# A change to a kernel

A Trainium2 kernel in Tile. Each change is traced through the code before it is run; then its result is given, and at the end why.

## The inputs

From the reference program:

~~~python
kernel_name = 'mk_adj_preln_d2_adj_64_726b22'
def setup_inputs(seed: int = 0):
    np.random.seed(seed)
    _w = jnp.asarray
    def _rec_inputs():
        import jax
        import jax.numpy as jnp
        _gk = jax.random.key(seed)
        x = -0.000929 + 1 * jax.random.normal(jax.random.fold_in(_gk, 1), (4096, 64), jnp.float32)
        _a = jax.random.bernoulli(jax.random.fold_in(_gk, 2), 0.0078125, (4096, 4096))
        _a = jnp.logical_or(_a, jnp.eye(4096, dtype=bool))
        _af = _a.astype(jnp.float32)
        _af = _af * jax.random.uniform(jax.random.fold_in(_gk, 3), (4096, 4096), jnp.float32, 0.05, 1)
        adj = _af
        return x, adj
    x, adj = _rec_inputs()
    def _L0_gnn_setup():
        import jax, jax.numpy as jnp
        import numpy as np
        HOP = 2
        N = 16384
        HIDDEN = 64
        key = jax.random.key(seed)
        k1, k2, k3 = jax.random.split(key, 3)
        user_embs = jax.random.normal(k1, (N, HIDDEN), dtype=jnp.float32)
        adj = jax.random.uniform(k2, (N, N), dtype=jnp.float32)
        limit = float(np.sqrt(6.0 / (2 * HIDDEN + HIDDEN)))
        W = jax.random.uniform(k3, (HOP, 2 * HIDDEN, HIDDEN), dtype=jnp.float32, minval=-limit, maxval=limit)
        return {'user_embs': user_embs, 'adj': adj, 'W': W}
    _L0_gnn_all = _L0_gnn_setup()
    _L0_gnn_in = {k: v for k, v in _L0_gnn_all.items() if k in ('W', )}
    del _L0_gnn_all
    def _L1_gnn_setup():
        import jax, jax.numpy as jnp
        import numpy as np
        N, D_IN, D_OUT = (8192, 64, 64)
        MAX_NEIGH = 100
        DECAY = 0.5
        key = jax.random.key(seed)
        k1, k2, k3, k4 = jax.random.split(key, 4)
        stdv = 1.0 / np.sqrt(D_OUT)
        inputs = {'input': jax.random.normal(k1, (N, D_IN), dtype=jnp.float32), 'adj': jax.random.randint(k2, (N, N), 0, 2).astype(jnp.float32), 'weight': jax.random.uniform(k3, (D_IN, D_OUT), minval=-stdv, maxval=stdv, dtype=jnp.float32), 'bias': jax.random.uniform(k4, (D_OUT,), minval=-stdv, maxval=stdv, dtype=jnp.float32)}
        return inputs
    _L1_gnn_all = _L1_gnn_setup()
    _L1_gnn_in = {k: v for k, v in _L1_gnn_all.items() if k in ('weight', 'bias', )}
    del _L1_gnn_all
    return {
        "x": x,
        "adj": adj,
        "L0_gnn_W": _L0_gnn_in["W"],
        "L1_gnn_weight": _L1_gnn_in["weight"],
        "L1_gnn_bias": _L1_gnn_in["bias"],
    }
~~~

## The kernel

This version passes the check below.

~~~python
from contextlib import ExitStack
from functools import partial
import concourse.bass as bass
import concourse.tile as tile
from concourse import mybir
from concourse._compat import with_exitstack
F32 = mybir.dt.float32
BF16 = mybir.dt.bfloat16
F32R = mybir.dt.float32r
U32 = mybir.dt.uint32
U16 = mybir.dt.uint16
U8 = mybir.dt.uint8
I8 = mybir.dt.int8
AF = mybir.ActivationFunctionType
ALU = mybir.AluOpType
AX = mybir.AxisListType
P = 128
K = 100
LOW = 138
SCALE = float(2 ** (LOW - K))
LN2 = 0.6931471805599453
EPS = 1e-5
FLAG = 128
FULL = 127
ZERO = FLAG + FULL - 1 - K
ONE = float(2**23)
@with_exitstack
def gnn_kernel(
    ctx: ExitStack,
    tc: tile.TileContext,
    x: bass.AP,
    adjA: bass.AP,
    weights: bass.AP,
    out: bass.AP,
):
    nc = tc.nc
    D = x.shape[-1]
    N = out.shape[0]
    HOPS = 2
    NB = N // P
    CB = 8
    NCH = NB // CB
    CW = CB * P
    C = 512
    NC = CW // C
    TC = C // P
    RING = 6
    MARGIN = 9
    HB = NB // 2
    assert K + HB <= FULL
    ctx.enter_context(tc.manual_schedule())
    cpool = ctx.enter_context(tc.tile_pool(name="cpool", bufs=1))
    tpool = ctx.enter_context(tc.tile_pool(name="tpool", bufs=5))
    spool = ctx.enter_context(tc.tile_pool(name="spool", bufs=2))
    pacc = ctx.enter_context(tc.tile_pool(name="pacc", bufs=2, space=bass.MemoryType.PSUM))
    plow = ctx.enter_context(tc.tile_pool(name="plow", bufs=2, space=bass.MemoryType.PSUM))
    pone = ctx.enter_context(tc.tile_pool(name="pone", bufs=1, space=bass.MemoryType.PSUM))
    def place(shape, dtype, tag, name):
        return cpool.tile(shape, dtype, tag=tag, name=name)
    code = [[place([P, CB, CW], U8, f"code{g}{J}", "codes") for J in range(NCH)] for g in range(NCH)]
    hxs = [place([P, CB, 2 * D], F32, f"hx{q}", "hx") for q in range(NCH)]
    at = lambda b: hxs[b // CB][:, b % CB, :]
    code_at = lambda g, b: code[g][b // CB][:, b % CB, :]
    pre1 = cpool.tile([P, NB, D], F32, name="pre1")
    after = cpool.tile([P, 2, N], U8, name="after")
    ring = [place([P, 2, CW], F32, f"ring{k}", "ring") for k in range(RING // 2)]
    mbuf = place([P, 2, 2, CW], U8, "mbuf", "mbuf")
    cnt = place([P, 2, 2, C], U16, "cnt", "cnt")
    places = [[v, 10**6, -1] for v in ring]
    for J in range(NCH):
        for j in range(NB // CB):
            v = code[J][j].rearrange("p b i -> p (b i)").bitcast(F32)
            v = v.rearrange("p (s i) -> p s i", i=CW)
            places.append([v, J * NB // 2 + (NB - CB * (j + 1)) // 2, -1])
    cnts = [[cnt[:, i, h] for h in range(2)] for i in range(2)]
    ov = out.rearrange("(p b) d -> p b d", b=NB)
    chunk = lambda q: slice(q * CB, (q + 1) * CB)
    flat = lambda ap: ap.rearrange("p b d -> p (b d)")
    def tmp(shape=None, dtype=F32, name="tmp"):
        return tpool.tile(shape or [P, C], dtype, tag="tmp", name=name)
    def one(name="one"):
        return pone.tile([P, C], F32, tag="one", name=name)
    def sums_of(name):
        return (
            pacc.tile([P, NC, C], F32, tag="acc", name=name),
            plow.tile([P, C], F32, tag="low", name=name + "_low"),
        )
    def two(name="two"):
        return pone.tile([P, C], F32, tag="two", name=name)
    def load_x(q):
        nc.sync.dma_start(pre1[:, chunk(q), :], x[q])
    wb = cpool.tile([P, HOPS * 2 + 2, D], F32, name="wb")
    wa = wb[:, HOPS * 2, :]
    bias_b = wb[:, HOPS * 2 + 1, :]
    wz = cpool.tile([P, 2, HOPS, 2, D], F32, name="wz")
    w0 = wb[:, 0, :]
    def load_weights():
        nc.sync.dma_start(wb, weights)
        for h in range(2):
            rows = slice(h * D, (h + 1) * D)
            nc.gpsimd.tensor_copy(
                wz[rows, h], wb[rows, : HOPS * 2].rearrange("p (k a) e -> p k a e", a=2)
            )
        nc.gpsimd.tensor_copy(both_w[:, 1, :].rearrange("p (h e) -> p h e", h=2), wz[:, :, 1, 1, :])
    warm = spool.tile([P, 1], F32, tag="warm", name="warm")
    nc.vector.memset(warm, 0.0)
    nc.scalar.activation(warm, warm, AF.Square)
    nc.vector.memset(wz, 0.0)
    diff = tmp([P, P], name="diff")
    nc.gpsimd.iota(
        diff, pattern=[[1, P]], base=0, channel_multiplier=-1,
        allow_small_or_imprecise_dtypes=True,
    )
    both_w = cpool.tile([P, 2, P], F32, name="both_w")
    ident = both_w[:, 0, :]
    nc.vector.tensor_scalar(ident, diff, 0.0, None, op0=ALU.is_equal)
    tri = cpool.tile([P, P], BF16, name="tri")
    nc.vector.tensor_scalar(tri, diff, 0.0, -1.0, op0=ALU.is_lt, op1=ALU.mult)
    off = cpool.tile([P, 1], F32, name="off")
    nc.vector.tensor_scalar(off, diff[:, P - 1 : P], float(2 * FULL), None, op0=ALU.mult)
    zero = cpool.tile([P, 1], F32, name="zero")
    nc.vector.memset(zero, -(ZERO + LOW) * LN2 - 5e-5)
    half = cpool.tile([P, CB], F32, name="half")
    nc.vector.memset(half, -0.5)
    def ln_relu(dst, src, scale=1.0):
        nb = src.shape[1]
        wide = lambda ap: ap[:, :, None].to_broadcast([P, nb, D])
        s1 = spool.tile([P, CB], F32, tag="s1", name="s1")[:, :nb]
        s2 = spool.tile([P, CB], F32, tag="s2", name="s2")[:, :nb]
        xc = tmp([P, CB, D], name="xc")[:, :nb]
        sq = tmp([P, CB, D], name="sq")[:, :nb]
        nc.vector.tensor_reduce(s1, src, axis=AX.X, op=ALU.add)
        nc.vector.scalar_tensor_tensor(xc, wide(s1), -1.0 / D, src, op0=ALU.mult, op1=ALU.add)
        nc.scalar.activation(sq, xc, AF.Square)
        yield
        nc.vector.tensor_reduce(s2, sq, axis=AX.X, op=ALU.add)
        nc.vector.tensor_scalar(s2, s2, scale**-2 / D, scale**-2 * EPS, op0=ALU.mult, op1=ALU.add)
        nc.gpsimd.tensor_tensor(s2, s2, half[:, :nb], op=ALU.pow)
        yield
        dst = xc if dst is None else dst
        nc.vector.scalar_tensor_tensor(dst, xc, 0.0, wide(s2), op0=ALU.max, op1=ALU.mult)
        return dst
    by_t = lambda ap: ap.rearrange("q (u p v) -> q u v p", u=2, v=2)
    def paired(po, terms):
        for n, (w, v) in enumerate(terms):
            for c in range(NC):
                nc.tensor.matmul(
                    po[c * D : (c + 1) * D, :], w(c), v(c),
                    start=n == 0, stop=n == len(terms) - 1,
                )
    def x1_of(po, I, terms):
        paired(po, terms + [(lambda c: wz[:, c, 0, 1], lambda c: flat(pre1[:, chunk(I), :]))])
        x1T = tmp(name="x1T")
        nc.scalar.activation(x1T, po, AF.Tanh)
        return x1T
    as_nodes = lambda ap: ap.rearrange("p (c t) e -> p t c e", c=NC)
    def mark_on_act(I, b, a):
        for r in range(2):
            m = code_at(I, b - r)
            sign = m.bitcast(I8)
            nc.scalar.activation(sign, a[:, r], AF.Sign)
            nc.scalar.activation(m, sign, AF.Square, scale=float((FLAG - 1 + 0.25) ** 0.5))
    def count_pair(I, b, a, marked):
        cnt = cnts[I % 2][b // HB]
        marks = [code_at(I, b - r) for r in range(2)]
        if not marked:
            m = mbuf[:, b // 2 % 2]
            nc.vector.tensor_scalar(
                m, a, 0.0, float(FLAG - 1), op0=ALU.not_equal, op1=ALU.mult
            )
            marks = [m[:, r] for r in range(2)]
        for r in range(2):
            q = code_at(I, b - r).bitcast(U16)
            if (b - r) % HB == HB - 1:
                nc.vector.tensor_scalar(
                    q, marks[r].bitcast(U16), float(FULL * 257), None, op0=ALU.add
                )
            else:
                nc.vector.tensor_tensor(q, marks[r].bitcast(U16), cnt, op=ALU.add)
            nc.vector.tensor_scalar(cnt, q, 0x7F7F, None, op0=ALU.bitwise_and)
    fused = lambda I, b: b < CB * I
    def agg_pair(acc, src, a, first, last):
        for c in range(NC):
            nc.tensor.matmul(
                acc[c * D : (c + 1) * D, :], src, a[:, c * C : (c + 1) * C],
                start=first, stop=last,
            )
    steps = []
    def step():
        while steps:
            try:
                next(steps[0])
                return
            except StopIteration:
                steps.pop(0)
    def features_T(I):
        pt = (two if I % 2 else one)(name="ph")
        for t in range(TC):
            for c in range(NC):
                nc.tensor.matmul(
                    pt[c * D : (c + 1) * D, t * P : (t + 1) * P],
                    hxs[I][:, c * TC + t, :D], ident, start=True, stop=True, skip_group_check=True,
                )
        nc.scalar.copy(
            by_t(flat(pre1[:, chunk(I), :])), pt.rearrange("q (u v p) -> q u v p", u=2, v=2)
        )
    def totals(I, both, tot):
        nc.vector.tensor_tensor(both.bitcast(U16), cnts[I % 2][0], cnts[I % 2][1], op=ALU.add)
        nc.scalar.copy(tot, both)
    def set_after(I, tot, banks):
        cols = slice(I * CW, (I + 1) * CW)
        for c, pb in enumerate(banks):
            nc.tensor.matmul(pb, tri, tot[:, c * C : (c + 1) * C], start=True, stop=True)
        for c, pb in enumerate(banks):
            nc.vector.tensor_scalar(
                after[:, 1, cols][:, c * C : (c + 1) * C], pb, off, float(K), op0=ALU.add, op1=ALU.min
            )
        early = after[:, 0, cols]
        nc.vector.tensor_scalar(
            early.bitcast(U16), cnts[I % 2][1], -1.0, float(FULL * 257), op0=ALU.mult, op1=ALU.add
        )
        nc.vector.tensor_tensor(
            early.bitcast(U16), early.bitcast(U16), after[:, 1, cols].bitcast(U16), op=ALU.add
        )
        nc.vector.tensor_scalar(early, early, float(K), None, op0=ALU.min)
    def x1_and_share(I, x1T, Fx):
        banks = [one(name="pt"), two(name="pt")]
        v = by_t(x1T)
        for h, pt in enumerate(banks):
            pt = pt.rearrange("p (t w q) -> p t w q", t=2, w=2)
            if Fx is not None:
                f = by_t(Fx)
                for t in range(2):
                    nc.tensor.matmul(
                        pt[:, t, 1, :].rearrange("p (c e) -> p c e", c=NC), f[:, h, t, :], wz[:, :, 1, 0, :],
                        start=t == 0, stop=False, skip_group_check=True,
                    )
            for t in range(2):
                nc.tensor.matmul(
                    pt[:, t, :, :], v[:, h, t, :], both_w,
                    start=Fx is None and t == 0, stop=True, skip_group_check=True,
                )
        return banks
    def halves_of(banks, w):
        for h, pt in enumerate(banks):
            yield h, pt.rearrange("p (t w c e) -> p t w c e", t=2, w=2, c=NC)[:, :, w]
    def take(dst, banks, w):
        for h, pt in halves_of(banks, w):
            nc.scalar.copy(as_nodes(dst)[:, 2 * h : 2 * h + 2], pt)
    def finish_row(I, acc, held):
        if I:
            T = [tmp(name="T") for _ in range(NC)]
            for c in range(NC):
                nc.scalar.copy(T[c][:D], acc[0][:D, c, :])
                nc.scalar.copy(T[c][D:], acc[1][c * D : (c + 1) * D])
            Fx = tmp(name="Fx")
            for c in range(NC):
                nc.scalar.copy(Fx[c * D : (c + 1) * D], acc[0][D:, c, :])
            terms = [(lambda c: w0, lambda c: T[c])]
        else:
            S = tmp(name="S")
            nc.scalar.copy(S, acc[1])
            Fx = None
            terms = [(lambda c: wz[:, c, 0, 0], lambda c: S)]
        tot = tmp([P, CW], BF16, name="tot")
        totals(I, tmp([P, CW], U8, name="both"), tot)
        yield
        x1T = x1_of(one(name="po"), I, terms)
        yield
        banks = x1_and_share(I, x1T, Fx)
        take(hxs[I][:, :, D:], banks, 0)
        if I == 0:
            yield
            own = [v for k in sorted(held) for v in held[k]]
            for n, (b, a) in enumerate(own):
                agg_pair(acc[0][:, 0, :], at(b)[:, D:], a, n == 0, n == len(own) - 1)
            held.clear()
            G = tmp(name="G")
            nc.scalar.copy(G, acc[0][:, 0, :])
            yield
            g = by_t(G)
            for h, pt in halves_of(banks, 1):
                for t in range(2):
                    nc.tensor.matmul(
                        pt[:, t], g[:, h, t, :], wz[:, :, 1, 0, :],
                        start=False, stop=True, skip_group_check=True,
                    )
        take(pre1[:, chunk(I), :], banks, 1)
        yield
        set_after(I, tot, [one(name="pb"), two(name="pb")])
        all_settle(I)
    settled = []
    def all_settle(I):
        settled.extend((J, I, s) for J in range(NCH) for s in (0, 4))
        settled.sort(key=lambda v: (-v[0], v[1], v[2]))
    def settle(at=0):
        J, g, s = settled.pop(at)
        q = code[g][J][:, s : s + 4, :].bitcast(U16)
        a = after[:, CB * J // HB, g * CW : (g + 1) * CW].bitcast(U16)
        nc.vector.tensor_tensor(
            q, q, a[:, None, :].to_broadcast([P, 4, CW // 2]), op=ALU.subtract
        )
    def sweep1():
        b0 = NB - 2
        load_x(NCH - 1)
        first = ln_relu(hxs[-1][:, CB - 2 :, :D], pre1[:, b0:, :])
        pairs = [(I, b) for I in range(NCH) for b in range(NB - 1, 0, -2)]
        tiles = []
        held = {}
        def load(upto, done):
            while len(tiles) < min(upto, len(pairs)):
                k = len(tiles)
                I, b = pairs[k]
                free = [v for v in places if k + MARGIN <= v[1] and v[2] < done and v[2] not in held]
                if not free:
                    assert k > done
                    return
                place = min(free, key=lambda v: v[2])
                place[2] = k
                a = place[0]
                n = NB - 1 - b
                if k == 0:
                    for r in range(2):
                        nc.sync.dma_start(a[:, r, :], adjA[I, n + r])
                else:
                    nc.sync.dma_start(a, adjA[I, n : n + 2].rearrange("r p i -> p r i"))
                tiles.append(a)
        marked = set()
        for k, (I, b) in enumerate(pairs):
            n = k % (NB // 2)
            if n == 0:
                acc = sums_of("acc")
            if k == 0:
                load(1, 0)
                load_x(2)
                load(2, 0)
                load_x(1)
                load(3, 0)
                load_x(0)
            if k == 9:
                load_weights()
            load(k + 5, k)
            if k == 0:
                next(first)
                next(first)
                rest = ln_relu(hxs[-1][:, : CB - 2, :D], pre1[:, NB - CB : b0, :])
                next(rest)
                for _ in first:
                    pass
                next(rest)
                more = ln_relu(hxs[2][:, :, :D], pre1[:, chunk(2), :])
                for _ in rest:
                    pass
                next(more)
                steps.append(more)
            if k in (2, 5):
                q = 1 - k // 3
                steps.append(ln_relu(hxs[q][:, :, :D], pre1[:, chunk(q), :]))
            a = tiles[k]
            count_pair(I, b, a, k in marked)
            for r in range(2):
                g = b - r
                if fused(I, g):
                    for c in range(NC):
                        nc.tensor.matmul(
                            acc[0][:, c, :], at(g), a[:, r, c * C : (c + 1) * C],
                            start=g == CB * I - 1, stop=g == 0,
                        )
                else:
                    agg_pair(acc[1], at(g)[:, :D], a[:, r], g == NB - 1, g == CB * I)
                if I == 0 and g < CB:
                    held.setdefault(k, []).append((g, a[:, r]))
            step()
            if k in (4, 6, 9, 13):
                features_T({4: 3, 6: 2, 9: 1, 13: 0}[k])
            j = k + (2 if k < NB // 2 - 2 else 3)
            if j < len(tiles):
                m = j % (NB // 2)
                if m % 2 == 1 and m >= 3 if j < NB // 2 else m % 3 == 2 and m > 3:
                    mark_on_act(*pairs[j], tiles[j])
                    marked.add(j)
            if I > 1 and n % 5 == 4:
                settle()
            if n == NB // 2 - 1 and I < NCH - 1:
                steps.append(finish_row(I, acc, held))
                step()
        while steps:
            step()
        return acc
    clock = {"PE": 0.0, "DVE": 0.0, "ACT": 0.0, "POOL": 0.0, "DMA": 0.0}
    def use(engine, us, after=0.0):
        clock[engine] = max(clock[engine], after) + us
        return clock[engine]
    def finish_last(acc):
        I = NCH - 1
        bytes_ = mbuf.rearrange("p a r i -> p (a r i)")
        tot = bytes_[:, 2 * CW :].bitcast(BF16)
        totals(I, bytes_[:, :CW], tot)
        S = tmp(name="S")
        nc.scalar.copy(S, acc[1])
        F = [tmp(name="F") for _ in range(NC)]
        for c in range(NC):
            nc.scalar.copy(F[c], acc[0][:, c, :])
        Fx = tmp(name="Fx")
        for c in range(NC):
            nc.scalar.copy(Fx[c * D : (c + 1) * D], acc[0][D:, c, :])
        use("ACT", 2.8, 0.2)
        yield
        po = one(name="po")
        x1T = x1_of(
            po, I, [(lambda c: wz[:, c, 0, 0], lambda c: S), (lambda c: wz[:, 0, 0, 0], lambda c: F[c])]
        )
        use("ACT", 0.65, use("PE", 2.3) + 0.2)
        yield
        banks = x1_and_share(I, x1T, Fx)
        take(hxs[I][:, :, D:], banks, 0)
        take(pre1[:, chunk(I), :], banks, 1)
        use("ACT", 1.5, use("PE", 2.8) + 0.2)
        yield
        set_after(I, tot, [one(name="pb"), two(name="pb")])
        feats[2] = place([P, CB, 2 * D], F32R, "cnt", "feat")
        use("DVE", 2.9, use("PE", 0.5) + 0.2)
        all_settle(I)
        space(feats[2].rearrange("p b d -> p (b d)"), clock["DVE"], 2)
    def finish_x2(I, acc):
        h = chunk(I)
        S = tmp(name="S")
        nc.scalar.copy(S, acc)
        xres = tmp([P, CB, D], name="xres")
        nc.sync.dma_start(xres, x[I])
        yield use("ACT", 0.6, clock["PE"] + 0.2) + 0.1
        pt = one(name="py")
        v = by_t(S)
        for t in range(TC):
            nc.tensor.matmul(
                pt[:, t * P : (t + 1) * P].rearrange("p (c e) -> p c e", c=NC),
                v[:, t // 2, t % 2, :], wz[:, :, 1, 0, :],
                start=True, stop=True, skip_group_check=True,
            )
        y = tmp([P, CB, D], name="y")
        nc.vector.tensor_tensor(
            as_nodes(y), pt.rearrange("p (t c e) -> p t c e", t=TC, c=NC), as_nodes(pre1[:, h, :]),
            op=ALU.add,
        )
        nc.scalar.activation(y, y, AF.Tanh)
        t = use("DVE", 0.7, use("PE", 1.15) + 0.2)
        yield use("ACT", 0.65, t + 0.1) - 0.5
        nc.vector.tensor_add(pre1[:, h, :], xres, y)
        t = use("DVE", 0.7, clock["ACT"] + 0.1)
        ln = ln_relu(None, pre1[:, h, :])
        next(ln)
        t = use("DVE", 1.4, t)
        yield use("ACT", 0.65, t + 0.1)
        next(ln)
        t = use("DVE", 0.9, clock["ACT"])
        yield use("POOL", 1.8, t + 0.1)
        try:
            next(ln)
        except StopIteration as stop:
            h2 = stop.value
        t = use("DVE", 0.9, clock["POOL"])
        if I == NCH - 1:
            feats[I] = feats[1] = place([P, CB, 2 * D], F32R, "mbuf", "feat")
        elif I == 0:
            feats[I] = feats[2]
        assert I > 1 or state["done"] >= CB * NCH * (2 - I)
        assert I != 2 or not any(w is lent[2] for w, _ in made[state["done"] :])
        hi, lo = feats[I][:, :, :D], feats[I][:, :, D:]
        nc.vector.tensor_scalar(hi, h2, SCALE, None, op0=ALU.mult)
        nc.vector.scalar_tensor_tensor(
            lo, h2, SCALE, hi.bitcast(F32), op0=ALU.mult, op1=ALU.subtract
        )
        ready[I] = use("DVE", 1.2, t + 0.1) + 0.2
        nc.gpsimd.tensor_tensor(
            pre1[:, h, :], pre1[:, h, :],
            bias_b[:, None, :].to_broadcast([P, CB, D]), op=ALU.add,
        )
    spaces = []
    lent = {}
    gone = []
    feats = {}
    def space(ap, t=0.0, until=None):
        if until is not None:
            lent[until] = ap
        if not any(ap is v for v in gone):
            spaces.append((ap, t))
    def give_back(J):
        gone.append(lent[J])
        spaces[:] = [v for v in spaces if v[0] is not lent[J]]
    def pair_space(tag, *ts):
        v = place([P, 2, CW], F32R, tag, "weights")
        for r in range(2):
            space(v[:, r, :], ts[r % len(ts)])
    parts = {}
    def part(g):
        return [parts[g // 2][:, g % 2, c, :] for c in range(NC)]
    order = {3: (0, 1, 2, 3), 2: (3, 0, 1, 2), 1: (2, 3, 0, 1), 0: (0, 1, 2, 3)}
    kept = {(3, 3), (2, 2), (1, 0), (1, 1)}
    units = [(J, g, n) for J in range(NCH - 1, -1, -1) for g in order[J] for n in range(CB)]
    sums = {}
    parted = set()
    ready = {}
    made = []
    done = {}
    chain = []
    state = {"bias": 0.0, "done": 0, "lead": 5.0}
    def convert():
        i = len(made)
        J, g, n = units[i]
        spaces.sort(key=lambda v: v[1])
        w, t = spaces.pop(0)
        v = (J, g, n // 4 * 4)
        if v in settled:
            settle(settled.index(v))
            done[J, g] = use("DVE", 1.25)
        t = max(t, done.get((J, g), 0.0) + 0.1)
        q = code[g][J][:, n, :]
        if max(clock["ACT"], t) + 1.05 > max(clock["DVE"], t) + 1.4 + state["bias"]:
            nc.vector.tensor_scalar(
                state["bits"], q, float(ZERO), ONE, op0=ALU.subtract, op1=ALU.mult
            )
            nc.vector.tensor_scalar(
                w, state["bits"].bitcast(F32), 2.0 ** (127 - LOW), None, op0=ALU.mult
            )
            t = use("DVE", 1.4, t)
        else:
            nc.scalar.activation(w, q, AF.Exp, scale=LN2, bias=zero)
            t = use("ACT", 1.05, t)
        made.append([w, t + 0.1])
    def decode():
        while True:
            ahead = len(made) - state["done"]
            now = clock["PE"] + (0.5 if chain and ahead >= 8 else state["lead"])
            if len(made) < len(units) and spaces and min(clock["DVE"], clock["ACT"]) <= now and (
                min(v[1] for v in spaces) <= now
            ):
                convert()
            elif settled and clock["DVE"] <= clock["PE"] + 1.5 and (
                not chain or max(clock["DVE"], clock["PE"]) <= max(chain[0][0], clock["PE"]) + 0.3
            ):
                J, g, s = settled[0]
                settle()
                done[J, g] = use("DVE", 1.25)
            else:
                return
    def layer1(n):
        for i in range(state["done"], min(state["done"] + n, len(units))):
            state["done"] += 1
            while len(made) <= i:
                convert()
            J, g, k = units[i]
            if k == 0 and g not in sums:
                sums[g] = pacc.tile([P, NC, C], F32, tag="acc", name="accl")
            first, last = k == 0 and (J + 1, g) not in kept, k == CB - 1 and (J, g) not in kept
            w = made[i][0]
            for c in range(NC):
                nc.tensor.matmul(
                    sums[g][:, c, :], feats[J][:, k, :], w[:, c * C : (c + 1) * C],
                    start=first, stop=last,
                )
            space(w, use("PE", 0.45, max(made[i][1], ready[J])) + 0.2)
            if k < CB - 1:
                continue
            t = clock["PE"] + 0.2
            if 0 < J < NCH - 1 or J and g % 2:
                pair_space(f"code{g}{J}", t)
            elif J:
                parts[g // 2] = place([P, 2, NC, C], F32, f"code{g}{J}", "parts")
            if (J, g) in kept:
                continue
            t = evict(J, g, sums.pop(g))
            if J == 0:
                outs.append((t + 0.1, partial(finish_out, g, part(g))))
    def evict(J, g, acc):
        t = clock["PE"] + 0.2
        new = g not in parted
        parted.add(g)
        for c, p in enumerate(part(g)):
            if not new:
                nc.vector.tensor_tensor(p, acc[:, c, :], p, op=ALU.add)
                t = use("DVE", 0.7, t)
            elif clock["ACT"] <= clock["DVE"]:
                nc.scalar.copy(p, acc[:, c, :])
                t = use("ACT", 0.65, t)
            else:
                nc.vector.tensor_copy(p, acc[:, c, :])
                t = use("DVE", 0.7, t)
        return t
    outs = []
    def finish_out(g, ys):
        last = g == order[0][-1]
        o = tmp(name="o")
        dst = ov[:, chunk(g), :]
        for hs in [range(NC)] if not last else [[0], [1]]:
            pt = (one if (g + hs[0]) % 2 else two)(name="pto")
            for h in hs:
                v = by_t(ys[h])
                for t in range(TC):
                    b = TC * h + t
                    nc.tensor.matmul(
                        pt[:, b * D : (b + 1) * D], v[:, t // 2, t % 2, :], wa,
                        start=b % (TC * len(hs)) == 0, stop=True, skip_group_check=True,
                    )
            s = slice(hs[0] * TC * D, (hs[-1] + 1) * TC * D)
            nc.vector.tensor_add(o[:, s], pt[:, s], flat(pre1[:, chunk(g), :])[:, s])
            b = slice(hs[0] * TC, (hs[-1] + 1) * TC)
            nc.sync.dma_start(dst[:, b, :], o[:, s].rearrange("p (t e) -> p t e", e=D))
        use("DVE", 0.7, use("PE", 2.2) + 0.2)
    def sweep2(acc):
        rings = sorted(range(RING // 2), key=lambda k: places[k][2])
        ring_all = [(k, r) for k in rings for r in range(2)]
        accs = {}
        state["bits"] = place([P, CW], U32, "hx0", "bits")
        plan = [(2, 16, 20), (3, 24, 32), (2, 20, 32), (1, 16, 32), (1, 8, 16), (0, 8, 32)]
        blocks = [(I, b) for I, b0, b1 in plan for b in range(b0, b1)]
        firsts = dict((v[0], v) for v in reversed(blocks))
        lasts = dict((v[0], v) for v in blocks)
        free = {s: 3.5 * (n // 2 - 2) for n, s in enumerate(ring_all)}
        slots = ring_all
        last = finish_last(acc)
        next(last)
        clock["DMA"] = -7.0
        total = len(blocks)
        n_late = 7 * CB
        def run_chain(now):
            if chain and chain[0][0] <= now:
                t, gen = chain.pop(0)
                t = next(gen, None)
                if t is not None:
                    chain.insert(0, (t, gen))
                return True
            return False
        def due(done_blocks):
            return (len(units) - n_late) * (done_blocks - 20) / (total - 20)
        def fill(s):
            while True:
                i = state["done"]
                if (
                    i + 2 > len(units) - n_late or units[i][0] not in ready or len(made) < i + 2
                    or max(ready[units[i][0]], made[i + 1][1]) > clock["PE"] + 0.3
                    or max(clock["DMA"], free[s]) + 1.33 + 2.2 < clock["PE"] + 0.9
                ):
                    return
                layer1(2)
                run_chain(clock["PE"])
                decode()
        seq = 0
        for n in range(0, total, 2):
            I, b = blocks[n]
            if n == 20:
                slots = ring_all[:4]
                pair_space(f"ring{rings[2]}", *(free[s] for s in ring_all[4:]))
            if I not in accs:
                accs[I] = two(name="acc1") if I == 1 else plow.tile([P, C], F32, tag="low", name="acc1")
            fill(slots[seq % len(slots)])
            for r in range(2):
                s = slots[seq % len(slots)]
                seq += 1
                a = ring[s[0]][:, s[1], :]
                nc.sync.dma_start(a, adjA[I, NB - 1 - b - r])
                landed = use("DMA", 1.33, free[s]) + 2.2
                agg_pair(accs[I], at(b + r)[:, D:], a, (I, b + r) == firsts[I], (I, b + r) == lasts[I])
                free[s] = use("PE", 0.9, landed)
            next(last, None)
            if (I, b) == (2, NB - 2):
                give_back(I)
            if (I, b + 1) == lasts[I]:
                gen = finish_x2(I, accs[I])
                chain.append((next(gen), gen))
            run_chain(clock["PE"])
            if I == 0:
                state["lead"] = 5.0 if chain else 3.0 if n >= total - 6 else 10.0
            decode()
            while state["done"] + 2 <= due(n + 2):
                J = units[state["done"]][0]
                if J not in ready or ready[J] > clock["PE"] + 1.0:
                    break
                layer1(2)
                run_chain(clock["PE"])
                decode()
        for k in rings[:2]:
            pair_space(f"ring{k}", free[k, 0], free[k, 1])
        state["lead"] = 2.5
        while state["done"] < len(units) or chain or outs:
            if 0 in ready:
                state["lead"] = 8.0
            if run_chain(clock["PE"]):
                decode()
                continue
            if len(outs) > 1 or outs and state["done"] == len(units):
                t, make = outs.pop(0)
                use("PE", 0.0, t)
                make()
                continue
            i = state["done"]
            if i < len(units) and units[i][0] in ready and ready[units[i][0]] <= clock["PE"] + 1.0:
                layer1(2)
                decode()
                continue
            decode()
            later = [x[0] for x in chain[:1]] + [t for t in ready.values()]
            clock["PE"] = min(t for t in later if t > clock["PE"])
    sweep2(sweep1())
def kernel(x, adj, L0_gnn_W, L1_gnn_weight, L1_gnn_bias):
    import numpy as np
    import concourse.bacc as bacc
    from concourse.bass_utils import run_bass_kernel_spmd
    adjA = np.asarray(adj).reshape(128, 4, 2, 2, 2, 128, 32).transpose(1, 6, 5, 2, 3, 0, 4)[:, ::-1]
    W = np.asarray(L0_gnn_W).reshape(4, 64, 64).transpose(1, 0, 2)
    bias = np.broadcast_to(np.asarray(L1_gnn_bias), (64, 1, 64))
    rows = np.concatenate([W, np.asarray(L1_gnn_weight)[:, None], bias], axis=1)
    arrays = {
        "x": np.ascontiguousarray(np.asarray(x).reshape(128, 4, 8, 64).transpose(1, 0, 2, 3)),
        "adjA": np.ascontiguousarray(adjA).reshape(4, 32, 128, 1024),
        "weights": np.ascontiguousarray(np.tile(rows, (2, 1, 1))),
    }
    nc = bacc.Bacc("TRN2", target_bir_lowering=False, num_devices=1)
    args = [
        nc.dram_tensor(f"in_{n}_dram", a.shape, F32, kind="ExternalInput").ap()
        for n, a in arrays.items()
    ]
    args.append(nc.dram_tensor("out_dram", np.shape(x), F32, kind="ExternalOutput").ap())
    with tile.TileContext(nc) as tc:
        gnn_kernel(tc, *args)
    r = run_bass_kernel_spmd(nc, [{f"in_{n}_dram": a for n, a in arrays.items()}], core_ids=[0])
    return r.results[0]["out_dram"]
~~~

## The check

Each version is built for the chip and then run in the instruction-level simulator with its race detector on. The run must end, and the outputs must be finite and agree with the reference within bounds. A version can fail by a data race, a semaphore race, a deadlock, NaN or inf, wrong values, a read of memory that it has not written, or a refusal by the build. The simulator fills memory that was never written with NaN and refuses most reads of bytes that still belong to an earlier tile. Tile gives a tile its slot at its first write; tiles of one tag take their slots in the order in which the code first writes them, while other ready work may be reordered; a deadlock over slots is found when the kernel is built.

## Change 1, to the kernel above

~~~diff
--- before.py
+++ after.py
@@ -62,9 +62,9 @@
     at = lambda b: hxs[b // CB][:, b % CB, :]
     code_at = lambda g, b: code[g][b // CB][:, b % CB, :]
     pre1 = cpool.tile([P, NB, D], F32, name="pre1")
-    after = cpool.tile([P, 2, N], U8, name="after")
     ring = [place([P, 2, CW], F32, f"ring{k}", "ring") for k in range(RING // 2)]
     mbuf = place([P, 2, 2, CW], U8, "mbuf", "mbuf")
+    after = [place([P, N], U8, f"after{h}", "after") for h in range(2)]
     cnt = place([P, 2, 2, C], U16, "cnt", "cnt")
     places = [[v, 10**6, -1] for v in ring]
     for J in range(NCH):
@@ -213,14 +213,14 @@
             nc.tensor.matmul(pb, tri, tot[:, c * C : (c + 1) * C], start=True, stop=True)
         for c, pb in enumerate(banks):
             nc.vector.tensor_scalar(
-                after[:, 1, cols][:, c * C : (c + 1) * C], pb, off, float(K), op0=ALU.add, op1=ALU.min
+                after[1][:, cols][:, c * C : (c + 1) * C], pb, off, float(K), op0=ALU.add, op1=ALU.min
             )
-        early = after[:, 0, cols]
+        early = after[0][:, cols]
         nc.vector.tensor_scalar(
             early.bitcast(U16), cnts[I % 2][1], -1.0, float(FULL * 257), op0=ALU.mult, op1=ALU.add
         )
         nc.vector.tensor_tensor(
-            early.bitcast(U16), early.bitcast(U16), after[:, 1, cols].bitcast(U16), op=ALU.add
+            early.bitcast(U16), early.bitcast(U16), after[1][:, cols].bitcast(U16), op=ALU.add
         )
         nc.vector.tensor_scalar(early, early, float(K), None, op0=ALU.min)
     def x1_and_share(I, x1T, Fx):
@@ -290,16 +290,21 @@
         set_after(I, tot, [one(name="pb"), two(name="pb")])
         all_settle(I)
     settled = []
+    rows = []
     def all_settle(I):
+        rows.append(I)
         settled.extend((J, I, s) for J in range(NCH) for s in (0, 4))
         settled.sort(key=lambda v: (-v[0], v[1], v[2]))
     def settle(at=0):
         J, g, s = settled.pop(at)
         q = code[g][J][:, s : s + 4, :].bitcast(U16)
-        a = after[:, CB * J // HB, g * CW : (g + 1) * CW].bitcast(U16)
+        a = after[CB * J // HB][:, g * CW : (g + 1) * CW].bitcast(U16)
         nc.vector.tensor_tensor(
             q, q, a[:, None, :].to_broadcast([P, 4, CW // 2]), op=ALU.subtract
         )
+        h = CB * J // HB
+        if len(rows) == NCH and not any(CB * v[0] // HB == h for v in settled):
+            space(place([P, CW], F32R, f"after{h}", "weights"), clock["DVE"] + 1.3)
     def sweep1():
         b0 = NB - 2
         load_x(NCH - 1)
@@ -503,8 +508,8 @@
     made = []
     done = {}
     chain = []
-    state = {"bias": 0.0, "done": 0, "lead": 5.0}
-    def convert():
+    state = {"done": 0, "lead": 5.0, "want": 4}
+    def convert(engine=None):
         i = len(made)
         J, g, n = units[i]
         spaces.sort(key=lambda v: v[1])
@@ -515,7 +520,7 @@
             done[J, g] = use("DVE", 1.25)
         t = max(t, done.get((J, g), 0.0) + 0.1)
         q = code[g][J][:, n, :]
-        if max(clock["ACT"], t) + 1.05 > max(clock["DVE"], t) + 1.4 + state["bias"]:
+        if engine == "DVE" or not engine and max(clock["ACT"], t) + 1.05 > max(clock["DVE"], t) + 1.4:
             nc.vector.tensor_scalar(
                 state["bits"], q, float(ZERO), ONE, op0=ALU.subtract, op1=ALU.mult
             )
@@ -531,10 +536,11 @@
         while True:
             ahead = len(made) - state["done"]
             now = clock["PE"] + (0.5 if chain and ahead >= 8 else state["lead"])
-            if len(made) < len(units) and spaces and min(clock["DVE"], clock["ACT"]) <= now and (
-                min(v[1] for v in spaces) <= now
-            ):
-                convert()
+            free = len(made) < len(units) and spaces and min(v[1] for v in spaces) <= now
+            if free and clock["ACT"] <= now:
+                convert("ACT")
+            elif free and clock["DVE"] <= clock["PE"] + 1.0 and ahead < state["want"]:
+                convert("DVE")
             elif settled and clock["DVE"] <= clock["PE"] + 1.5 and (
                 not chain or max(clock["DVE"], clock["PE"]) <= max(chain[0][0], clock["PE"]) + 0.3
             ):
@@ -647,7 +653,7 @@
         seq = 0
         for n in range(0, total, 2):
             I, b = blocks[n]
-            if n == 20:
+            if n == 12:
                 slots = ring_all[:4]
                 pair_space(f"ring{rings[2]}", *(free[s] for s in ring_all[4:]))
             if I not in accs:
@@ -670,6 +676,7 @@
             run_chain(clock["PE"])
             if I == 0:
                 state["lead"] = 5.0 if chain else 3.0 if n >= total - 6 else 10.0
+                state["want"] = 16
             decode()
             while state["done"] + 2 <= due(n + 2):
                 J = units[state["done"]][0]
~~~

### Trace

1. Hunks in order.
   - Hunk 1: `after`, one [P, 2, N] U8 tile, becomes two [P, N] U8 tiles with tags `after0` and `after1` in `cpool` (bufs=1).
   - Hunk 2: `set_after` addresses `after[1]` and `after[0]`.
   - Hunk 3: a list `rows`; `settle` reads `after[CB*J//HB]`, and at a half's end places a [P, CW] F32R tile on its tag and lends it as weight space.
   - Hunks 4 and 5: `state` loses `bias` and gains `want`; `convert` takes an engine.
   - Hunk 6: `decode` chooses ACT or DVE itself.
   - Hunk 7: the third ring pair is lent at n == 12 instead of 20.
   - Hunk 8: `want` becomes 16 when I == 0.

2. Space. N is 4096, so each half takes 4096 bytes per partition, and the two together equal the former 8192. The new tile is 1024 x 4 = 4096 bytes, so neither tag grows. `bits`, `feat` and the rest keep their sizes. Closed.

3. Who writes `after[h]` before a read? `set_after(I)` writes `after[1][:, cols]` in two halves of 512, then `early = after[0][:, cols]` from `cnts` and `after[1]`. `all_settle(I)` appends that row's entries only afterwards, both in `finish_row` and in `finish_last`. A settle of (J, g, s) reads columns g*1024 to g*1024+1023, written by `set_after(g)`. For J = 0, 1 the index 8*J//16 is 0; for J = 2, 3 it is 1, as before. The bitcast to U16 gives 512 elements, matching `CW // 2`. Closed.

4. Can the replacement tile be placed while the old half is still needed? The guard is `len(rows) == NCH and not any(CB * v[0] // HB == h for v in settled)`. `rows` reaches 4 in the fourth `all_settle`, which follows the last `set_after`. Settles in sweep 1 (`if I > 1 and n % 5 == 4`) see at most 3 rows, so even an emptied list lends nothing. After the fourth row, each half has entries from row 3, and the last of them popped fires the condition once, because later pops carry the other half's h. That settle's `tensor_tensor` is emitted before `space(place(...))`. The new tile's first write comes from a later `convert`, so all old accesses precede it in the code and the slot dependence points backwards. Closed.

5. Names: `space`, `spaces`, `clock` and `gone` are closure variables defined before `sweep2(sweep1())` runs. `rows` in `load_weights` is a local. `space` receives a tile rather than a slice, and `w[:, c*C:(c+1)*C]` and `activation(w, q, ...)` act on it as on other tiles passed directly (`tmp` results). Its dtype F32R matches the other weight spaces. The list is changed inside `convert`: `spaces.pop(0)` comes first, then `settle`, which appends, so nothing is iterated meanwhile. Closed.

6. `convert("ACT")`: the test `engine == "DVE" or not engine and ...` is false, so the ACT branch runs. `"DVE"` is true at once. With None, the old comparison runs without the bias. The removed key has no other reader; the only uses of `state["bias"]` were the initialiser and this line. Both branches write the same w from the same q, and `bits` is touched by DVE alone. `bits` sits on tag `hx0`; every block in `plan` has b of at least 8, so hx0 is not read in sweep 2. Closed.

7. `decode` progress: each branch adds to `made` or pops `settled`, else returns. `free` requires a non-empty `spaces`, because `and spaces and min(...)` short-circuits. It ends. In `layer1`, `while len(made) <= i: convert()` pops a space without a test. At that moment all earlier units have been issued, so every space not given back has returned. From n = 12 the ring pair is in the list, and `layer1` needs `ready[3]`, which cannot exist before the chain for row 3, begun at n = 10, finishes some 8 µs later on the model clock. By then n = 12 has normally passed. Even earlier, the `feats[2]` space exists from `finish_last`, whose last stage runs at n = 4. Closed.

8. Ring hand-over at n = 12. Does a later DMA or matmul touch the third pair's old tile? `seq` rises by 2 for each pair, so it is 12 there. `slots = ring_all[:4]` is set before `fill(slots[seq % len(slots)])`, and 12 % 4 = 0. `ring_all[4:]` is `rings[2]`, r = 0 and 1; it was last used at seq 10 and 11, the trip n = 10. Those matmuls are already emitted. `free` holds a time for both entries. From then only two ring tiles are addressed, and they are lent only after the loop. `due` below 20 is negative, which forces nothing. Closed.

9. The builder assertions depend on the new pace. The plan has 4+8+12+16+8+24 = 72 blocks.
   - Row 1 ends at n = 46. `due(48)` is 72*28/52, about 38.8, so done reaches at least 37 if rows are ready; 32 is required.
   - Row 0 ends at n = 70, where `due(72)` = 72, against 64 required.
   Both hold with margin.

10. The third assertion needs no outstanding weight in `lent[2]` when `finish_x2(2)` writes features. `give_back(2)` runs at n = 22, and the chain starts on that same trip. Outstanding units are limited by spaces: one lent tile, two ring halves, one or two `after` tiles, and any pair freed by row-3 units, so about five to seven. The chain's modelled time adds to about 9 µs, over three pairs of 2.66 µs DMA. `due(30)` is 13.8 and `due(24)` 5.5, so some eight units are forced meanwhile, and `fill` may add more. A tile still in flight at n = 22 is thus normally consumed, and `space` refuses it afterwards through `gone`. More spaces make this tighter than before, and the exact clock is not fully tracked by hand. It leans to holding.

11. Could the new order make a slot cycle or a race? Lent spaces return only after the `layer1` matmuls are emitted, so a writer of w always stands later in the code than the reader it waits for. `tmp` tiles and `one`/`two` banks keep their order of first writes inside the generators. A second chain starting early would need S and xres while the first is unfinished. The five buffers suffice: S is released after the transposing matmuls and xres after the add, both before the later requests. The `acc` tag still rotates by unit order, which is unchanged. Tile supplies the semaphores for WAR on `code`, `bits` and weights. The order of engine work changes.

12. Weighing: the riskiest new access is the first weight write into an `after` slot, closed by the `len(rows) == NCH` guard with the half-empty test. The only open point is the third assertion, where the count favours success. No fault is certain on any schedule, and the values computed are unchanged. The forecast is a pass, with a small chance of a build-time assertion.

Verdict before the run: it passes the check (chance of passing: 86 in 100).

### Result

The version passed the check.

## Why change 1 passed

A near version deadlocked:

~~~text
DeadlockException: Deadlock detected!
Tile weights_1097 (needed by I-1098, InstActivation from kernel.py::529) is waiting for a slot of tag 'after1' of pool 'cpool' (bufs=1); all of that tag's slots are held by after_101.
If the tiles on a line above must be live at the same time, raise bufs= for their tag or give some of them another tag.
  line 727, in kernel: with tile.TileContext(nc) as tc:
~~~

From that version to this one:

~~~diff
--- before.py
+++ after.py
@@ -291,5 +291,7 @@
         all_settle(I)
     settled = []
+    rows = []
     def all_settle(I):
+        rows.append(I)
         settled.extend((J, I, s) for J in range(NCH) for s in (0, 4))
         settled.sort(key=lambda v: (-v[0], v[1], v[2]))
@@ -301,6 +303,7 @@
             q, q, a[:, None, :].to_broadcast([P, 4, CW // 2]), op=ALU.subtract
         )
-        if len(settled) in (0, 2 * NCH * HB // CB) and "bits" in state:
-            space(place([P, CW], F32R, f"after{len(settled) and 1}", "weights"), clock["DVE"] + 1.3)
+        h = CB * J // HB
+        if len(rows) == NCH and not any(CB * v[0] // HB == h for v in settled):
+            space(place([P, CW], F32R, f"after{h}", "weights"), clock["DVE"] + 1.3)
     def sweep1():
         b0 = NB - 2
~~~

The weakest place is the lending of an `after` half as weight space. With `bufs=1`, the weight tile can only take the slot once `after_101` has no accesses left.

The near version lent a half by list length: `len(settled) in (0, 2 * NCH * HB // CB)`, that is 0 or 16, once `"bits" in state`. Three rows give 24 entries; sweep 1 settles 6 (`n` = 4, 9, 14 for `I` = 2 and 3), leaving 18. `bits` is set at the start of `sweep2`, while row 3 enters `settled` only at `n` = 4. The `decode` calls before that can settle 18 down to 16. The test then lends `after1` although 4 of its entries remain and row 3 has not been written into it. The activation I-1098 wants `after1` for `weights_1097`, while later writes and reads still hold `after_101`: the deadlock in the message. By the `use` figures this happens at the first trip, `n` = 0, where `convert("ACT")` then writes the lent tile; the trip itself is not printed.

`len(rows) == NCH` blocks any lending before the fourth `set_after`, and `not any(CB * v[0] // HB == h for v in settled)` waits for that half's last settle. The settle is emitted before `space(place(...))`, so every old access precedes the new tile's first write. The rule comes from the message and the code.

On a chip. No chip run of this version is shown, and a pass in the simulator leaves that open.

The trace in hindsight. The forecast was right. Step 4 decided it: it tied the lending to the fourth row and to the half's last entry, and placed the settle before the lending. No step's conclusion is shown false. One figure is short: by the `use` calls the chain's last stage resumes at least 9.4 µs after its start and sets `ready` near 11.9 µs, not the 8 µs of step 7, which only strengthens that step's point. Recounted: 128 units less 56 late leave 72; `due(48)` is about 38.8 and `due(72)` is 72; `seq` is 12 at `n` = 12, after slots 4 and 5 served `n` = 10. Step 10 left the clock partly untracked and rested on a lean; the pass shows that its assertion held in this build. Its chain time of about 9 µs is a model figure, not run.

To carry over. When a tile's single slot is lent to another tile once a work list drains, check that the test proves all producers have added their entries; a list length can match while a later row is still to come.
